# Output phase: the VectorE group body split into a centring half and a normalising half, interleaved over pairs of groups

A Trainium2 kernel in raw Bass, reviewed for correctness before it was run.

## The reference

~~~python
import numpy as np
import jax
import jax.numpy as jnp
def _softmax(x, axis=-1):
    return jax.nn.softmax(x, axis=axis)
def _gelu(x):
    return jax.nn.gelu(x, approximate=True)
def _silu(x):
    return jax.nn.silu(x)
def _sigmoid(x):
    return jax.nn.sigmoid(x)
def _layernorm(x, axis=-1, eps=1e-05):
    m = jnp.mean(x, axis=axis, keepdims=True)
    v = jnp.var(x, axis=axis, keepdims=True)
    return (x - m) / jnp.sqrt(v + eps)
def _scatter_add(tgt, idx, src, axis=0):
    return tgt.at[idx].add(src)
def _segment_sum(src, seg, n):
    return jax.ops.segment_sum(src, seg, n)
kernel_name = 'mk_gnn_preln_d1_gnn_r8_a35705'
def setup_inputs(seed: int=0):
    np.random.seed(seed)
    _w = jnp.asarray
    def _rec_inputs():
        import jax
        import jax.numpy as jnp
        _gk = jax.random.key(seed)
        x = -0.0005121 + 1.001 * jax.random.normal(jax.random.fold_in(_gk, 1), (12500, 64), jnp.float32)
        _s = jax.random.randint(jax.random.fold_in(_gk, 2), (100000,), 0, 12500, jnp.int32)
        _d = jax.random.randint(jax.random.fold_in(_gk, 3), (100000,), 0, 12500, jnp.int32)
        _loop = jnp.arange(12500, dtype=jnp.int32)
        src = jnp.concatenate([_s, _d, _loop])
        dst = jnp.concatenate([_d, _s, _loop])
        _o = jnp.argsort(dst, stable=True)
        src = src[_o]
        dst = dst[_o]
        edge_attr_32 = 0.000283511 + 1.00007 * jax.random.normal(jax.random.fold_in(_gk, 11), (212500, 32), jnp.float32)
        return (x, src, dst, edge_attr_32)
    x, src, dst, edge_attr_32 = _rec_inputs()
    def _L0_gnn_setup():
        import math
        import jax, jax.numpy as jnp
        import numpy as np
        N_NODES = 6250
        N_EDGES = 75000
        IN_CH = 64
        HEADS = 2
        C = 64
        HC = HEADS * C
        EDGE_DIM = 32
        def _layernorm(x, g, b, eps=1e-05):
            m = jnp.mean(x, axis=-1, keepdims=True)
            v = jnp.mean(jnp.square(x - m), axis=-1, keepdims=True)
            return (x - m) / jnp.sqrt(v + eps) * g + b
        key = jax.random.key(seed)
        ks = jax.random.split(key, 12)
        s = 0.05
        return {'x': jax.random.normal(ks[0], (N_NODES, IN_CH), jnp.float32), 'edge_index': jax.random.randint(ks[1], (2, N_EDGES), 0, N_NODES, dtype=jnp.int64), 'edge_attr': jax.random.normal(ks[2], (N_EDGES, EDGE_DIM), jnp.float32), 'Wq': s * jax.random.normal(ks[3], (IN_CH, HC), jnp.float32), 'bq': jnp.zeros((HC,), jnp.float32), 'Wk': s * jax.random.normal(ks[4], (IN_CH, HC), jnp.float32), 'bk': jnp.zeros((HC,), jnp.float32), 'Wv': s * jax.random.normal(ks[5], (IN_CH, HC), jnp.float32), 'bv': jnp.zeros((HC,), jnp.float32), 'We': s * jax.random.normal(ks[6], (EDGE_DIM, HC), jnp.float32), 'Wp': s * jax.random.normal(ks[7], (HC, IN_CH), jnp.float32), 'bp': jnp.zeros((IN_CH,), jnp.float32), 'ln1_g': jnp.ones((IN_CH,), jnp.float32), 'ln1_b': jnp.zeros((IN_CH,), jnp.float32), 'ln2_g': jnp.ones((IN_CH,), jnp.float32), 'ln2_b': jnp.zeros((IN_CH,), jnp.float32), 'W1': s * jax.random.normal(ks[8], (IN_CH, IN_CH), jnp.float32), 'b1': jnp.zeros((IN_CH,), jnp.float32), 'W2': s * jax.random.normal(ks[9], (IN_CH, IN_CH), jnp.float32), 'b2': jnp.zeros((IN_CH,), jnp.float32)}
    _L0_gnn_all = _L0_gnn_setup()
    _L0_gnn_in = {k: v for k, v in _L0_gnn_all.items() if k in ('Wq', 'bq', 'Wk', 'bk', 'Wv', 'bv', 'We', 'Wp', 'bp', 'ln1_g', 'ln1_b', 'ln2_g', 'ln2_b', 'W1', 'b1', 'W2', 'b2')}
    del _L0_gnn_all
    return {'x': x, 'src': src, 'dst': dst, 'edge_attr_32': edge_attr_32, 'L0_gnn_Wq': _L0_gnn_in['Wq'], 'L0_gnn_bq': _L0_gnn_in['bq'], 'L0_gnn_Wk': _L0_gnn_in['Wk'], 'L0_gnn_bk': _L0_gnn_in['bk'], 'L0_gnn_Wv': _L0_gnn_in['Wv'], 'L0_gnn_bv': _L0_gnn_in['bv'], 'L0_gnn_We': _L0_gnn_in['We'], 'L0_gnn_Wp': _L0_gnn_in['Wp'], 'L0_gnn_bp': _L0_gnn_in['bp'], 'L0_gnn_ln1_g': _L0_gnn_in['ln1_g'], 'L0_gnn_ln1_b': _L0_gnn_in['ln1_b'], 'L0_gnn_ln2_g': _L0_gnn_in['ln2_g'], 'L0_gnn_ln2_b': _L0_gnn_in['ln2_b'], 'L0_gnn_W1': _L0_gnn_in['W1'], 'L0_gnn_b1': _L0_gnn_in['b1'], 'L0_gnn_W2': _L0_gnn_in['W2'], 'L0_gnn_b2': _L0_gnn_in['b2']}
def reference(x, src, dst, edge_attr_32, L0_gnn_Wq, L0_gnn_bq, L0_gnn_Wk, L0_gnn_bk, L0_gnn_Wv, L0_gnn_bv, L0_gnn_We, L0_gnn_Wp, L0_gnn_bp, L0_gnn_ln1_g, L0_gnn_ln1_b, L0_gnn_ln2_g, L0_gnn_ln2_b, L0_gnn_W1, L0_gnn_b1, L0_gnn_W2, L0_gnn_b2):
    import jax
    import jax.numpy as jnp
    def _L0_gnn_ref(x, edge_index, edge_attr, Wq, bq, Wk, bk, Wv, bv, We, Wp, bp, ln1_g, ln1_b, ln2_g, ln2_b, W1, b1, W2, b2):
        import math
        import jax, jax.numpy as jnp
        import numpy as np
        N_NODES = 6250
        N_EDGES = 75000
        IN_CH = 64
        HEADS = 2
        C = 64
        HC = HEADS * C
        EDGE_DIM = 32
        def _layernorm(x, g, b, eps=1e-05):
            m = jnp.mean(x, axis=-1, keepdims=True)
            v = jnp.mean(jnp.square(x - m), axis=-1, keepdims=True)
            return (x - m) / jnp.sqrt(v + eps) * g + b
        n = x.shape[0]
        residual = x
        h = _layernorm(x, ln1_g, ln1_b)
        q = (h @ Wq + bq).reshape(n, HEADS, C)
        k = (h @ Wk + bk).reshape(n, HEADS, C)
        v = (h @ Wv + bv).reshape(n, HEADS, C)
        src, tgt = (edge_index[0], edge_index[1])
        e = (edge_attr @ We).reshape(-1, HEADS, C)
        qi = q[tgt]
        kj = k[src] + e
        vj = v[src] + e
        alpha = jnp.sum(qi * kj, axis=-1) / math.sqrt(C)
        amax = jax.ops.segment_max(alpha, tgt, num_segments=n)
        ex = jnp.exp(alpha - amax[tgt])
        den = jax.ops.segment_sum(ex, tgt, num_segments=n)
        a = ex / (den[tgt] + 1e-08)
        agg = jax.ops.segment_sum(a[:, :, None] * vj, tgt, num_segments=n)
        out = agg.reshape(n, HC) @ Wp + bp
        out = out + residual
        res2 = out
        o = _layernorm(out, ln2_g, ln2_b)
        o = jax.nn.gelu(o @ W1 + b1, approximate=False) @ W2 + b2
        return o + res2
    edge_index = jnp.stack([src, dst])
    h = jnp.maximum(_layernorm(x, axis=-1), 0.0)
    x = x + _L0_gnn_ref(h, edge_index, edge_attr_32, L0_gnn_Wq, L0_gnn_bq, L0_gnn_Wk, L0_gnn_bk, L0_gnn_Wv, L0_gnn_bv, L0_gnn_We, L0_gnn_Wp, L0_gnn_bp, L0_gnn_ln1_g, L0_gnn_ln1_b, L0_gnn_ln2_g, L0_gnn_ln2_b, L0_gnn_W1, L0_gnn_b1, L0_gnn_W2, L0_gnn_b2)
    return x
_drawn_inputs = setup_inputs
def setup_inputs(seed=0):
    import zlib
    import numpy as np
    out = dict(_drawn_inputs(seed))
    spreads = {'L0_gnn_bq': (0.0, 0.8),
     'L0_gnn_bk': (0.0, 0.8),
     'L0_gnn_bv': (0.0, 0.1),
     'L0_gnn_bp': (0.0, 0.1),
     'L0_gnn_ln1_g': (1.0, 0.6),
     'L0_gnn_ln1_b': (0.0, 0.54),
     'L0_gnn_ln2_g': (1.0, 0.6),
     'L0_gnn_ln2_b': (0.0, 0.8),
     'L0_gnn_b1': (0.0, 0.553),
     'L0_gnn_b2': (0.0, 0.1)}
    factors = {'L0_gnn_Wq': 5.515, 'L0_gnn_Wk': 6.644}
    for name, (base, spread) in spreads.items():
        noise = np.random.default_rng([zlib.crc32(name.encode()), seed]).standard_normal(out[name].shape)
        drawn = base * np.exp(spread * noise) if base else spread * noise
        out[name] = jnp.asarray(drawn.astype(out[name].dtype))
    for name, factor in factors.items():
        out[name] = (out[name] * factor).astype(out[name].dtype)
    return out
~~~

## The kernel before

This version passed the check below.

Parts that the change does not touch are left out, as marked.

~~~python
import numpy as np
import concourse.bass as bass
from concourse import mybir
from contextlib import ExitStack
F32 = mybir.dt.float32
I32 = mybir.dt.int32
ALU = mybir.AluOpType
ACT = mybir.ActivationFunctionType
X_AXIS = mybir.AxisListType.X
ENG = mybir.EngineType
N, C = 12500, 64
E, CE = 212500, 32
H = 2
Z = C + CE + 1
P = 128
NP, NT = 125, 100
T = 128
K = 32
G = 8
NG = K // G
CHUNKS = -(-E // (K * T))
TILES = CHUNKS * K
JB = TILES // P
PRE = 128
PADDED = PRE + TILES * T + T
LAST_TILES, LAST_ROWS = divmod(E - (TILES - G) * T, T)
R = H * K
NARROW, WIDE = 32, 128
NW = N + WIDE
BIG = 1e30
EPS = 1e-5
PARTS, PT = 4, 25
OT = 4
OGROUPS = NT // OT
FULL_P = 112
def gnn_kernel(nc, x, src, dst, edge_attr, Wq, bq, Wk, bk, Wv, bv, We, Wp, bp,
               ln1_g, ln1_b, ln2_g, ln2_b, W1, b1, W2, b2, out):
    ctx = ExitStack()
    with ctx:
        ctx.enter_context(nc.allow_non_contiguous_dma(reason="weight vectors as columns, tile ends"))
        def sb(name, shape, dt=F32):
            return ctx.enter_context(nc.sbuf_tensor(name, shape, dt))
        def sem(name):
            return ctx.enter_context(nc.semaphore(name))
        table = nc.dram_tensor("table", [N, C], F32).ap()
        h_rows = nc.dram_tensor("h_rows", [N, C], F32).ap()
        dst_pad = nc.dram_tensor("dst_pad", [1, PADDED], I32).ap()
        dst_rows = nc.dram_tensor("dst_rows", [TILES, T], F32).ap()
        src_cols = nc.dram_tensor("src_cols", [P, TILES], I32).ap()
        rel_cols = nc.dram_tensor("rel_cols", [P, TILES], F32).ap()
# ... lines 51 to 90 left out
        wvT = early(C, H * Z).rearrange("c (h n) -> c h n", h=H)
        assert taken[0] <= 2 * 1024
        wp = sb("wp", [C, H, C])
        cols = sb("cols", [C, 5])
# ... lines 95 to 124 left out
        banks = [ctx.enter_context(nc.psum_tensor(f"bank{i}", [P, 512], F32)) for i in range(8)]
# ... lines 126 to 154 left out
        SEGS = 5
# ... lines 156 to 158 left out
        with nc.Block() as block:
# ... lines 160 to 171 left out
            def _(act):
# ... lines 173 to 212 left out
                for i, (s, p) in enumerate(act_order):
                    ln_work(s, p)
                    if i % 2 == 1 and done < 8:
# ... lines 216 to 221 left out
                        if done == 4:
                            act.wait_ge(ids_c, 4)
                            act.dma_start(src_cols, src_t).then_inc(src_out, 16)
                assert done == 8
                act.wait_ge(rel_ok, 1)
                act.dma_start(rel_cols, rel_t).then_inc(lists_out, 16)
# ... lines 228 to 272 left out
            def _(dve):
# ... lines 274 to 280 left out
                nc.vector.tensor_copy(src_f, src_i).then_inc(ids_f, 1)
                def centre(frm, st, cut):
                    link(nc.vector.tensor_reduce(st, frm[:, cut, :], X_AXIS, ALU.add))
                    link(nc.vector.tensor_scalar(st, st, 1.0 / C, None, ALU.mult))
                    nc.vector.tensor_tensor(xs[:, cut, :], frm[:, cut, :], st.unsqueeze(2).broadcast_to([NP, PT, C]),
                                            ALU.subtract).then_inc(ln_dve, 1)
                def segment(s, p):
                    cut = slice(p * PT, (p + 1) * PT)
                    if s == 0:
                        dve.wait_ge(x_in[p], 32)
                        centre(xs, stat[0:NP, 0, cut], cut)
                    elif s in (1, 3):
                        dve.wait_ge(ln_act, ln_at[s - 1, p])
                        nc.vector.tensor_reduce(stat[0:NP, s, cut], hn[:, cut, :], X_AXIS, ALU.add)\
                          .then_inc(ln_dve, 1)
                    elif s == 2:
                        dve.wait_ge(ln_act, ln_at[1, p])
                        inv = stat[0:NP, 4, cut]
                        link(nc.vector.reciprocal(inv, stat[0:NP, 1, cut]))
                        nc.vector.scalar_tensor_tensor(hs[:, cut, :], xs[:, cut, :], 0.0,
                                                       inv.unsqueeze(2).broadcast_to([NP, PT, C]),
                                                       ALU.max, ALU.mult).then_inc(h_ready, 1)
                        dve.wait_ge(h_ready, p + 1)
                        centre(hs, stat[0:NP, 2, cut], cut)
                    else:
                        dve.wait_ge(ln_act, ln_at[3, p])
                        inv = stat[0:NP, 5, cut]
                        link(nc.vector.reciprocal(inv, stat[0:NP, 3, cut]))
                        nc.vector.tensor_tensor(hn[:, cut, :], xs[:, cut, :], inv.unsqueeze(2).broadcast_to([NP, PT, C]),
                                                ALU.mult).then_inc(hn_ready, 1)
                for s, p in order:
                    segment(s, p)
                dve.wait_ge(src_out, 16)
                B = TILES // 4
# ... lines 315 to 361 left out
        def slot(par, g):
            return par * NG + g
        def over_chunks(eng, first, body, last):
            c = first
            if c % 2:
                body(c, 1, c // 2)
                c += 1
            pairs = (last - c) // 2
            with eng.Fori(c // 2, c // 2 + pairs) as i:
                body(i * 2, 0, i)
                body(i * 2 + 1, 1, i)
            if c + 2 * pairs < last:
                body(last - 1, (last - 1) % 2, (last - 1) // 2)
        def edge_phase(W, TB):
            BT = 256 // W
            NB = K // BT
            PB = BT // TB
            ZB = min(4, BT)
            HB = BT // ZB
# ... lines 381 to 488 left out
            IN_SUMS, IN_SCORES, IN_SCAN = NB, NB, 14
# ... lines 490 to 579 left out
            def dve_step(dve, c, par, half, sums=True):
# ... lines 581 to 585 left out
                    if sums and b + 1 < NB:
                        dve_weights(dve, own, c - 1, b + 1)
                    if sums:
                        dve.wait_ge(scan_done, c)
                        nc.vector.memset(spare[:, :], 0.0)
                        v = windows(ENG.DVE, keys_b[:, :], b)
                    dve_scores(dve, own, c, par, half, b)
                    if sums:
                        dve_add(dve, c - 1, b, v)
                dve_scan(dve, own, c, par)
                assert own.n == (per_step if sums else IN_SCORES + IN_SCAN), own.n
            def vector(dve):
                dve_step(dve, 0, 0, 0, sums=False)
                over_chunks(dve, 1, lambda c, par, half: dve_step(dve, c, par, half), CHUNKS)
                own = Own(dve, (CHUNKS - 1) * per_step + IN_SCORES + IN_SCAN)
                dve_weights(dve, own, CHUNKS - 1, 0)
                for b in range(NB):
                    if b + 1 < NB:
                        dve_weights(dve, own, CHUNKS - 1, b + 1)
                    nc.vector.memset(spare[:, :], 0.0)
                    dve_add(dve, CHUNKS - 1, b, windows(ENG.DVE, keys_b[:, :], b))
                dve.wait_ge(acc_added, CHUNKS * NB * PB)
            return tensor, scalar, vector
        narrow_phase = edge_phase(NARROW, 2)
        wide_phase = edge_phase(WIDE, 1)
        def either(engine, builder, which):
            _, v = nc.values_load_multi_w_load_instructions(narrow_i[0:1, 0:1], engines=(engine,), min_val=0, max_val=1,
                                                            skip_runtime_bounds_check_because="a comparison's result")
            with builder.If(v[0] > 0):
                narrow_phase[which](builder)
            with builder.Else():
                wide_phase[which](builder)
        with nc.Block() as block:
            @block.gpsimd
            def _(pool):
                def gather(c, par, half):
                    for g in range(NG):
                        if g == 0:
                            wait_apart(pool, idx_in[par], half * 16 + 16)
                        if not (isinstance(c, int) and c < 2):
                            wait_apart(pool, tiles_summed, (c - 2) * K + (g + 1) * G)
                        for k in range(g * G, (g + 1) * G):
                            pool.indirect_dma_start(z[:, par * K + k, 0:C], None, table,
                                                    bass.IndirectOffsetOnAxis(ap=idx[:, par, k:k + 1], axis=0))\
                                .then_inc(gathered[slot(par, g)], 16)
                gather(0, 0, 0)
                gather(1, 1, 0)
                over_chunks(pool, 2, gather, CHUNKS)
            @block.sync
            def _(sp):
                def attrs(c, par, g):
                    cols_ = z[:, par * K + g * G:par * K + (g + 1) * G, C:C + CE]
                    first = (c * NG + g) * G * T
                    sp.dma_start(cols_, edge_attr[bass.ds(first, G * T), :].rearrange("(k p) f -> p k f", p=T))\
                      .then_inc(attrs_in[slot(par, g)], 16)
                def loads(c, par, half, last=False):
                    early = isinstance(c, int) and c < 2
                    if not early:
                        for g in range(NG):
                            sp.wait_ge(gathered[slot(par, g)], half * (16 * G))
                    sp.dma_start(idx[:, par, :], src_cols[:, bass.ds(c * K, K)]).then_inc(idx_in[par], 16)
                    if not early:
                        sp.wait_ge(scan_done, c - 1)
                    sp.dma_start(rel[:, par, :], rel_cols[:, bass.ds(c * K, K)]).then_inc(meta_in[par], 16)
                    ends = dst_pad[0, bass.ds(c * (K * T) + (PRE - 1), (K + 1) * T)].rearrange("(k e) -> k e", e=T)[:, 0:2]
                    sp.dma_start(keys[:, par, :].rearrange("a (k two) -> a k two", two=2), ends.unsqueeze(0))\
                      .then_inc(meta_in[par], 16)
                    for h in range(H):
                        sp.dma_start(drow[h * K:(h + 1) * K, par, :], dst_rows[bass.ds(c * K, K), :]).then_inc(meta_in[par], 16)
                    for g in range(NG):
                        if not early:
                            sp.wait_ge(tiles_summed, (c - 2) * K + (g + 1) * G)
                        if last and g == NG - 1:
                            k0, e0 = par * K + g * G, (TILES - G) * T
                            sp.dma_start(z[:, k0:k0 + LAST_TILES, C:C + CE],
                                         edge_attr[e0:e0 + LAST_TILES * T, :].rearrange("(k p) f -> p k f", p=T))\
                              .then_inc(attrs_in[slot(par, g)], 16)
                            sp.dma_start(z[0:LAST_ROWS, k0 + LAST_TILES, C:C + CE], edge_attr[e0 + LAST_TILES * T:E, :])\
                              .then_inc(attrs_in[slot(par, g)], 16)
                        else:
                            attrs(c, par, g)
                loads(0, 0, 0)
                loads(1, 1, 0)
                over_chunks(sp, 2, lambda c, par, half: loads(c, par, half), CHUNKS - 2)
                loads(CHUNKS - 2, 0, CHUNKS // 2 - 1)
                loads(CHUNKS - 1, 1, CHUNKS // 2 - 1, last=True)
            @block.tensor
            def _(pe):
                for q in range(NT // OT):
                    if q >= 2:
                        pe.wait_ge(hn_c, q - 1)
                    for t in range(OT):
                        last = nc.tensor.transpose(zt_ps[q % 2][0:C, t * NP:(t + 1) * NP], hn[:, q * OT + t, :], ident[0:NP, 0:NP])
                    last.then_inc(hn_t, 1)
                pe.wait_ge(w_dve, 1)
                uz, uh = unit[:, 0:Z], unit[:, Z:Z + C + 1]
                for i, (w, last_row) in enumerate(((wq, 0), (wk, 1), (wv, 2))):
                    n = C + 1 if i == 0 else Z
                    for h in range(H):
                        o = banks[3 + i][0:C, h * 128:h * 128 + n]
                        hc = slice(h * C, (h + 1) * C)
                        nc.tensor.matmul(o, w[:, hc], spread_q[:, :] if i == 0 else spread[:, :], start=True, stop=False)
                        if i:
                            nc.tensor.matmul(o, we[:, hc], spread_e[:, :], start=False, stop=False)
                        last = nc.tensor.matmul(o, bias[:, i, hc], uh if i == 0 else uz, start=False, stop=True)
                    last.then_inc(w_pe, 1)
                pe.wait_ge(w_act, 3)
                for h in range(H):
                    last = nc.tensor.matmul(banks[6][0:C + 1, h * 128:h * 128 + Z], wqT[:, h, :], wkT[:, h, :], start=True, stop=True)
                last.then_inc(w_pe, 1)
                for h in range(H):
                    last = nc.tensor.matmul(banks[7][0:Z, h * 128:h * 128 + C], wvT[:, h, :], wp[:, h, :], start=True, stop=True)
                last.then_inc(w_pe, 1)
                nc.tensor.matmul(banks[2][0:C, 0:1], w1[:, :], cols[:, 3:4], start=True, stop=True).then_inc(w_pe, 1)
                pe.wait_ge(w_act, 5)
                pe.wait_ge(hn_c, NT // OT)
                pe.wait_ge(w_dve, 2)
                pe.wait_ge(z_ones, 1)
                either(ENG.PE, pe, 0)
            @block.scalar
            def _(act):
                def columns(q):
                    act.wait_ge(hn_t, q + 1)
                    v = hnT[0:C, 0:N].rearrange("c (p t) -> c t p", t=NT)[:, q * OT:(q + 1) * OT, :]
                    nc.scalar.activation(v, zt_ps[q % 2][0:C, 0:OT * NP].rearrange("c (t p) -> c t p", p=NP), ACT.Copy)\
                      .then_inc(hn_c, 1)
                for q in range(NT // OT):
                    columns(q)
                for i, (w, n) in enumerate(((wqT, C + 1), (wkT, Z), (wvT, Z))):
                    act.wait_ge(w_pe, i + 1)
                    nc.scalar.activation(w[:, :, :], banks[3 + i][0:C, 0:256].rearrange("c (h n) -> c h n", h=H)[:, :, 0:n],
                                         ACT.Copy).then_inc(w_act, 1)
                act.wait_ge(w_pe, 4)
                nc.scalar.activation(amat[:, :, :], banks[6][0:C + 1, 0:256].rearrange("c (h n) -> c h n", h=H)[:, :, 0:Z],
                                     ACT.Copy, scale=1.0 / np.sqrt(C).item()).then_inc(w_act, 1)
                act.wait_ge(w_pe, 5)
                nc.scalar.activation(vmat[:, :, 0:C], banks[7][0:Z, 0:256].rearrange("c (h n) -> c h n", h=H)[:, :, 0:C],
                                     ACT.Copy).then_inc(w_act, 1)
                either(ENG.Activation, act, 1)
            @block.vector
            def _(dve):
                k = [0]
                def link(ins):
                    k[0] += 1
                    ins.then_inc(w_late, 1)
                    dve.wait_ge(w_late, k[0])
                nc.vector.memset(z[:, :, Z - 1:Z], 1.0).then_inc(z_ones, 1)
                link(nc.vector.memset(spread[:, :], 0.0))
                g, b = cols[:, 0:1], cols[:, 1:2]
                link(nc.vector.tensor_scalar(spread[:, 0:C], ident[0:C, 0:C], g, None, ALU.mult))
                link(nc.vector.tensor_copy(spread[:, Z - 1:Z], b))
                link(nc.vector.tensor_scalar(spread_q[:, 0:C], ident[0:C, 0:C], g, None, ALU.mult))
                link(nc.vector.tensor_copy(spread_q[:, C:C + 1], b))
                link(nc.vector.tensor_copy(spread_e[:, C:C + CE], ident[0:CE, 0:CE]))
                link(nc.vector.memset(unit[:, Z - 1:Z], 1.0))
                nc.vector.memset(unit[:, Z + C:Z + C + 1], 1.0).then_inc(w_dve, 1)
                link(nc.vector.memset(keep[:, :], -BIG))
                link(nc.vector.memset(keep2[:, :], -BIG))
                link(nc.vector.memset(carry[:, :], 0.0))
                link(nc.vector.tensor_copy(vmat[:, :, C:C + 1].rearrange("z h a -> z (h a)"),
                                           ident[0:Z, Z - 1:Z].broadcast_to([Z, H])))
                dve.wait_ge(w_pe, 6)
                link(nc.vector.tensor_tensor(b1c[:, :], banks[2][0:C, 0:1], cols[:, 4:5], ALU.add))
                nc.vector.tensor_scalar(w1[:, :], w1[:, :], cols[:, 2:3], None, ALU.mult).then_inc(w_dve, 1)
                dve.wait_ge(w_dve, 2)
                dve.wait_ge(hn_c, NT // OT)
                nc.vector.memset(acc[0:Z, :, :], 0.0).then_inc(acc_zero, 1)
                either(ENG.DVE, dve, 2)
        at = [0]
        def room(n, shape_to, np_=NP):
            v = zflat[0:np_, at[0]:at[0] + n]
            at[0] += n
            return v.rearrange(*shape_to[0:1], **shape_to[1])
        tc_ = ("p (t c) -> p t c", dict(c=C))
        GS = OT * C
        st = [room(H * OT * NP, ("z (h t p) -> z h t p", dict(h=H, t=OT)), Z) for _ in range(2)]
        hb = [room(GS, tc_) for _ in range(2)]
        xb = [room(GS, tc_) for _ in range(2)]
        oo = [room(GS, tc_) for _ in range(2)]
        ob = [room(GS, tc_) for _ in range(2)]
        assert at[0] <= 2 * K * Z
        oc = [prod[0:NP, i * GS:(i + 1) * GS].rearrange("p (t c) -> p t c", c=C) for i in range(2)]
        osq = [wmat[0:NP, 0, i * GS:(i + 1) * GS].rearrange("p (t c) -> p t c", c=C) for i in range(2)]
        fin = [wmat[0:NP, 1, i * GS:(i + 1) * GS].rearrange("p (t c) -> p t c", c=C) for i in range(2)]
        oT = [zT[0:C, 0, i * 512:i * 512 + OT * NP] for i in range(2)]
        hT = [zT[0:C, 1, i * 512:i * 512 + OT * NP] for i in range(2)]
        den = [stat[0:NP, 0:H, i * OT:(i + 1) * OT] for i in range(2)]
        den_r = [stat[0:NP, 2:2 + H, i * OT:(i + 1) * OT] for i in range(2)]
        mean = [stat[0:NP, 4, i * OT:(i + 1) * OT] for i in range(2)]
        var = [stat[0:NP, 5, i * OT:(i + 1) * OT] for i in range(2)]
        inv = [stat[0:NP, 4, 16 + i * OT:16 + (i + 1) * OT] for i in range(2)]
        hx_in = [sem(f"hx_in{i}") for i in range(2)]
        out_done = [sem(f"out_done{i}") for i in range(2)]
        st_ready, pr_ready, pr_read = sem("st_ready"), sem("pr_ready"), sem("pr_read")
        hbp_ready, xb_ready, o_ready, ox_ready = sem("hbp_ready"), sem("xb_ready"), sem("o_ready"), sem("ox_ready")
        oc_ready, sq_ready, var_ready, sd_ready, norm_ready = (sem("oc_ready"), sem("sq_ready"), sem("var_ready"),
                                                               sem("sd_ready"), sem("norm_ready"))
        oT_ps, oT_sb, hid_ps, hid_sb, y_ps, fin_ready = (sem("oT_ps"), sem("oT_sb"), sem("hid_ps"), sem("hid_sb"),
                                                         sem("y_ps"), sem("fin_ready"))
        dve_c = sem("dve_c")
        LINKS = 7
        with nc.Block() as block:
            @block.sync
            def _(sp):
                def load(g, s):
                    for v, to in ((h_v, hb[s]), (x_v, xb[s])):
                        node_dma(sp, to, v[:, bass.ds(g * OT, OT), :], hx_in[s])
                def store(g, s):
                    sp.wait_ge(fin_ready, g + 1)
                    node_dma(sp, out_v[:, bass.ds(g * OT, OT), :], fin[s], out_done[s])
                load(0, 0)
                load(1, 1)
                with sp.Fori(0, OGROUPS // 2 - 1) as i:
                    for s in range(2):
                        sp.wait_ge(ox_ready, i * 2 + (s + 1))
                        load(i * 2 + (s + 2), s)
                        store(i * 2 + s, s)
                sp.wait_ge(ox_ready, OGROUPS - 2)
                load(OGROUPS - 1, 0)
                store(OGROUPS - 3, 0)
                store(OGROUPS - 2, 1)
                store(OGROUPS - 1, 0)
                sp.wait_ge(out_done[0], (OGROUPS + 1) // 2 * 32)
                sp.wait_ge(out_done[1], OGROUPS // 2 * 32)
            @block.scalar
            def _(act):
                def stage(g, s, i):
                    if not isinstance(g, int) or g > 1:
                        act.wait_ge(pr_ready, g - 1)
                    v = acc[0:Z, :, 0:N].rearrange("z h (p t) -> z h t p", t=NT)[:, :, bass.ds(g * OT, OT), :]
                    for h in range(H):
                        last = nc.scalar.activation(st[s][:, h], v[:, h], ACT.Copy)
                        last.then_inc(st_ready, 1)
                def deviation(g, s):
                    act.wait_ge(oc_ready, g + 1)
                    nc.scalar.activation(osq[s], oc[s], ACT.Square).then_inc(sq_ready, 1)
                    act.wait_ge(var_ready, g + 1)
                    nc.scalar.activation(var[s], var[s], ACT.Sqrt, bias=eps_col[0:NP, :], scale=1.0 / C).then_inc(sd_ready, 1)
                def transposed(g, s):
                    act.wait_ge(oT_ps, g + 1)
                    nc.scalar.activation(oT[s], banks[4][0:C, 0:OT * NP], ACT.Copy).then_inc(oT_sb, 1)
                def hidden(g, s):
                    act.wait_ge(hid_ps, g + 1)
                    nc.scalar.activation(hT[s], banks[5][0:C, 0:OT * NP], ACT.Gelu, bias=b1c[:, :]).then_inc(hid_sb, 1)
                def pair(g, i):
                    stage(g + 1, 0, i)
                    deviation(g, 1)
                    if not (isinstance(g, int) and g == OGROUPS - 2):
                        stage(g + 2, 1, i)
                    deviation(g + 1, 0)
                    transposed(g, 1)
                    transposed(g + 1, 0)
                    hidden(g, 1)
                    hidden(g + 1, 0)
                stage(0, 0, 0)
                stage(1, 1, 0)
                deviation(0, 0)
                transposed(0, 0)
                hidden(0, 0)
                with act.Fori(0, OGROUPS // 2 - 1) as i:
                    pair(i * 2 + 1, i)
                pair(OGROUPS - 2, 0)
            @block.gpsimd
            def _(pool):
                def body(g, s, i):
                    pool.wait_ge(hx_in[s], i * 64 + 64)
                    nc.gpsimd.tensor_tensor(hb[s], hb[s], rows[0:NP, 0, :].unsqueeze(1).broadcast_to([NP, OT, C]), ALU.add)\
                      .then_inc(hbp_ready, 1)
                    nc.gpsimd.tensor_tensor(xb[s], xb[s], rows[0:NP, 1, :].unsqueeze(1).broadcast_to([NP, OT, C]), ALU.add)\
                      .then_inc(xb_ready, 1)
                    pool.wait_ge(o_ready, g + 1)
                    pool.wait_ge(xb_ready, g + 1)
                    if not isinstance(g, int) or g > 1:
                        pool.wait_ge(fin_ready, g - 1)
                    nc.gpsimd.tensor_tensor(ob[s], oo[s], xb[s], ALU.add).then_inc(ox_ready, 1)
                body(0, 0, 0)
                body(1, 1, 0)
                with pool.Fori(1, OGROUPS // 2) as i:
                    body(i * 2, 0, i)
                    body(i * 2 + 1, 1, i)
                body(OGROUPS - 1, 0, OGROUPS // 2)
            @block.tensor
            def _(pe):
                def project(g, s):
                    pe.wait_ge(st_ready, g * H + H)
                    if not (isinstance(g, int) and g < 2):
                        pe.wait_ge(pr_read, g * H - H)
                    for h in range(H):
                        for t in range(OT):
                            last = nc.tensor.matmul(banks[2 * s + h][0:NP, t * (C + 1):(t + 1) * (C + 1)], st[s][:, h, t, :], vmat[:, h, :],
                                                    start=True, stop=True)
                    last.then_inc(pr_ready, 1)
                def turn(g, s):
                    wait_apart(pe, norm_ready, g + 1)
                    if not (isinstance(g, int) and g == 0):
                        wait_apart(pe, oT_sb, g)
                    for t in range(OT):
                        last = nc.tensor.transpose(banks[4][0:C, t * NP:(t + 1) * NP], oc[s][:, t, :], ident[0:NP, 0:NP])
                    last.then_inc(oT_ps, 1)
                def hidden(g, s):
                    wait_apart(pe, oT_sb, g + 1)
                    if not (isinstance(g, int) and g == 0):
                        wait_apart(pe, hid_sb, g)
                    nc.tensor.matmul(banks[5][0:C, 0:OT * NP], w1[:, :], oT[s], start=True, stop=True).then_inc(hid_ps, 1)
                def mlp_out(g, s):
                    pe.wait_ge(hid_sb, g + 1)
                    if not (isinstance(g, int) and g < 2):
                        pe.wait_ge(fin_ready, g - 1)
                    for t in range(OT):
                        last = nc.tensor.matmul(banks[6 + s][0:NP, t * C:(t + 1) * C], hT[s][:, t * NP:(t + 1) * NP], w2[:, :],
                                                start=True, stop=True)
                    last.then_inc(y_ps, 1)
                def pair(g):
                    project(g + 1, 0)
                    turn(g, 1)
                    hidden(g, 1)
                    if not (isinstance(g, int) and g == OGROUPS - 2):
                        project(g + 2, 1)
                    turn(g + 1, 0)
                    mlp_out(g, 1)
                    hidden(g + 1, 0)
                    mlp_out(g + 1, 0)
                project(0, 0)
                project(1, 1)
                turn(0, 0)
                hidden(0, 0)
                mlp_out(0, 0)
                with pe.Fori(0, OGROUPS // 2 - 1) as i:
                    pair(i * 2 + 1)
                pair(OGROUPS - 2)
            @block.vector
            def _(dve):
                def body(g, s, i):
                    n = [0]
                    def link(ins):
                        n[0] += 1
                        ins.then_inc(dve_c, 1)
                        dve.wait_ge(dve_c, g * LINKS + n[0])
                    dve.wait_ge(pr_ready, g + 1)
                    pr = [banks[2 * s + h][0:NP, 0:OT * (C + 1)].rearrange("p (t c) -> p t c", c=C + 1) for h in range(H)]
                    for h in range(H):
                        link(nc.vector.tensor_scalar(den[s][:, h, :], pr[h][:, :, C], 1e-8, None, ALU.add))
                    link(nc.vector.reciprocal(den_r[s], den[s]))
                    if not (isinstance(g, int) and g < 2):
                        dve.wait_ge(ox_ready, g - 1)
                        dve.wait_ge(oT_ps, g - 1)
                    for h, to in enumerate((oo[s], oc[s])):
                        nc.vector.tensor_tensor(to, pr[h][:, :, 0:C], den_r[s][:, h, :].unsqueeze(2).broadcast_to([NP, OT, C]),
                                                ALU.mult).then_inc(pr_read, 1)
                    dve.wait_ge(pr_read, g * H + H)
                    link(nc.vector.tensor_tensor(oo[s], oo[s], oc[s], ALU.add))
                    dve.wait_ge(hbp_ready, g + 1)
                    nc.vector.tensor_tensor(oo[s], oo[s], hb[s], ALU.add).then_inc(o_ready, 1)
                    dve.wait_ge(o_ready, g + 1)
                    link(nc.vector.tensor_reduce(mean[s], oo[s], X_AXIS, ALU.add))
                    link(nc.vector.tensor_scalar(mean[s], mean[s], 1.0 / C, None, ALU.mult))
                    nc.vector.tensor_tensor(oc[s], oo[s], mean[s].unsqueeze(2).broadcast_to([NP, OT, C]), ALU.subtract)\
                      .then_inc(oc_ready, 1)
                    dve.wait_ge(sq_ready, g + 1)
                    nc.vector.tensor_reduce(var[s], osq[s], X_AXIS, ALU.add).then_inc(var_ready, 1)
                    dve.wait_ge(sd_ready, g + 1)
                    link(nc.vector.reciprocal(inv[s], var[s]))
                    nc.vector.tensor_tensor(oc[s], oc[s], inv[s].unsqueeze(2).broadcast_to([NP, OT, C]), ALU.mult)\
                      .then_inc(norm_ready, 1)
                    assert n[0] == LINKS, n[0]
                def finish(g, s, i):
                    dve.wait_ge(y_ps, g + 1)
                    dve.wait_ge(ox_ready, g + 1)
                    if not (isinstance(g, int) and g < 2):
                        dve.wait_ge(out_done[s], i * 32)
                    nc.vector.tensor_tensor(fin[s], banks[6 + s][0:NP, 0:OT * C].rearrange("p (t c) -> p t c", c=C), ob[s],
                                            ALU.add).then_inc(fin_ready, 1)
                body(0, 0, 0)
                body(1, 1, 0)
                finish(0, 0, 0)
                body(2, 0, 1)
                finish(1, 1, 0)
                with dve.Fori(1, OGROUPS // 2) as i:
                    body(i * 2 + 1, 1, i)
                    finish(i * 2, 0, i)
                    body(i * 2 + 2, 0, i)
                    finish(i * 2 + 1, 1, i)
                finish(OGROUPS - 1, 0, OGROUPS // 2)
    return nc
_INS = ["x", "src", "dst", "edge_attr_32"] + [
    "L0_gnn_" + n for n in ("Wq", "bq", "Wk", "bk", "Wv", "bv", "We", "Wp", "bp", "ln1_g", "ln1_b", "ln2_g", "ln2_b",
                            "W1", "b1", "W2", "b2")]
def kernel(**inputs):
    import concourse.bacc as _bacc
    from concourse.bass_utils import run_bass_kernel_spmd as _run
    nc = _bacc.Bacc("TRN2", target_bir_lowering=False, num_devices=1)
    arrays, args = {}, []
    for name in _INS:
        a = np.ascontiguousarray(inputs[name])
        arrays[f"in_{name}"] = a
        args.append(nc.dram_tensor(f"in_{name}", a.shape, mybir.dt.from_np(a.dtype), kind="ExternalInput").ap())
    out = nc.dram_tensor("out_0", (N, C), F32, kind="ExternalOutput").ap()
    gnn_kernel(nc, *args, out)
    return _run(nc, [arrays], core_ids=[0]).results[0]["out_0"]
~~~

## The change

The last phase handles 25 groups of four node columns, and VectorE used to wait inside each group for ScalarE's square and square root. The change splits the body into `centre` and `normalise`. It centres two groups back to back and puts the finishing adds of the previous pair between the halves, so that ScalarE's work on the deviations is hidden. `inv_ready` replaces one of the counted links, so `LINKS` drops to 6, and `finish` now receives its `out_done` target directly.

~~~diff
--- before.py
+++ after.py
@@ -782,9 +782,10 @@
                                                                sem("sd_ready"), sem("norm_ready"))
         oT_ps, oT_sb, hid_ps, hid_sb, y_ps, fin_ready = (sem("oT_ps"), sem("oT_sb"), sem("hid_ps"), sem("hid_sb"),
                                                          sem("y_ps"), sem("fin_ready"))
         dve_c = sem("dve_c")
-        LINKS = 7
+        LINKS = 6
+        inv_ready = sem("inv_ready")
         with nc.Block() as block:
             @block.sync
             def _(sp):
                 def load(g, s):
@@ -914,9 +915,9 @@
                     pair(i * 2 + 1)
                 pair(OGROUPS - 2)
             @block.vector
             def _(dve):
-                def body(g, s, i):
+                def centre(g, s):
                     n = [0]
                     def link(ins):
                         n[0] += 1
                         ins.then_inc(dve_c, 1)
@@ -940,33 +941,46 @@
                     link(nc.vector.tensor_reduce(mean[s], oo[s], X_AXIS, ALU.add))
                     link(nc.vector.tensor_scalar(mean[s], mean[s], 1.0 / C, None, ALU.mult))
                     nc.vector.tensor_tensor(oc[s], oo[s], mean[s].unsqueeze(2).broadcast_to([NP, OT, C]), ALU.subtract)\
                       .then_inc(oc_ready, 1)
+                    assert n[0] == LINKS, n[0]
+                def normalise(g, s):
                     dve.wait_ge(sq_ready, g + 1)
                     nc.vector.tensor_reduce(var[s], osq[s], X_AXIS, ALU.add).then_inc(var_ready, 1)
                     dve.wait_ge(sd_ready, g + 1)
-                    link(nc.vector.reciprocal(inv[s], var[s]))
+                    nc.vector.reciprocal(inv[s], var[s]).then_inc(inv_ready, 1)
+                    dve.wait_ge(inv_ready, g + 1)
                     nc.vector.tensor_tensor(oc[s], oc[s], inv[s].unsqueeze(2).broadcast_to([NP, OT, C]), ALU.mult)\
                       .then_inc(norm_ready, 1)
-                    assert n[0] == LINKS, n[0]
                 def finish(g, s, i):
                     dve.wait_ge(y_ps, g + 1)
                     dve.wait_ge(ox_ready, g + 1)
                     if not (isinstance(g, int) and g < 2):
-                        dve.wait_ge(out_done[s], i * 32)
+                        dve.wait_ge(out_done[s], i)
                     nc.vector.tensor_tensor(fin[s], banks[6 + s][0:NP, 0:OT * C].rearrange("p (t c) -> p t c", c=C), ob[s],
                                             ALU.add).then_inc(fin_ready, 1)
-                body(0, 0, 0)
-                body(1, 1, 0)
+                centre(0, 0)
+                normalise(0, 0)
+                centre(1, 1)
+                centre(2, 0)
                 finish(0, 0, 0)
-                body(2, 0, 1)
+                normalise(1, 1)
+                normalise(2, 0)
+                centre(3, 1)
+                centre(4, 0)
                 finish(1, 1, 0)
-                with dve.Fori(1, OGROUPS // 2) as i:
-                    body(i * 2 + 1, 1, i)
-                    finish(i * 2, 0, i)
-                    body(i * 2 + 2, 0, i)
-                    finish(i * 2 + 1, 1, i)
-                finish(OGROUPS - 1, 0, OGROUPS // 2)
+                finish(2, 0, 32)
+                normalise(3, 1)
+                normalise(4, 0)
+                with dve.Fori(2, OGROUPS // 2) as i:
+                    centre(i * 2 + 1, 1)
+                    centre(i * 2 + 2, 0)
+                    finish(i * 2 - 1, 1, i * 32 - 32)
+                    finish(i * 2, 0, i * 32)
+                    normalise(i * 2 + 1, 1)
+                    normalise(i * 2 + 2, 0)
+                finish(OGROUPS - 2, 1, OGROUPS // 2 * 32 - 32)
+                finish(OGROUPS - 1, 0, OGROUPS // 2 * 32)
     return nc
 _INS = ["x", "src", "dst", "edge_attr_32"] + [
     "L0_gnn_" + n for n in ("Wq", "bq", "Wk", "bk", "Wv", "bv", "We", "Wp", "bp", "ln1_g", "ln1_b", "ln2_g", "ln2_b",
                             "W1", "b1", "W2", "b2")]
~~~

## The check

The check is the build for the chip, then a run in the instruction-level simulator with its race detector on. The run must end, and the outputs must be finite and agree with the reference within bounds. The ways it can end:

A. it passes
B. a data race: two accesses to the same memory (SBUF, PSUM or DRAM) that nothing orders, a PSUM bank conflict among them
C. a semaphore race: a wait that different increments can meet, or an increment or clear that is not ordered with a wait and can change what the wait sees
D. deadlock or hang: instructions wait on each other for ever, whether the build finds the cycle, the simulator stops, or the run times out
E. NaN or inf turns up in an output or on the way
F. wrong values: finite, but they differ from the reference by more than the check allows
G. a read of memory that was never written or still holds another tile's data, or an access out of bounds
H. the build refuses the kernel: no space, an operand or instruction that the hardware rules do not allow, or a check of the builder such as low-precision accumulation
I. the chip stops the program with an error

## The review, before the run

Only VectorE's order and its own link counts change. The other four engines keep their programs, so the main risk is a wait cycle.

**New VectorE order.** The order is centre 0, normalise 0, centre 1, centre 2, finish 0, normalise 1, normalise 2, centre 3, centre 4, finish 1, finish 2, normalise 3, normalise 4. Each loop trip then runs centre 2i+1, centre 2i+2, finish 2i-1, finish 2i and the two normalises. The old order ran finish 1 before body 3.

**Place of least trust: centre 4 ahead of finish 1.** `centre(4, 0)` keeps `dve.wait_ge(hbp_ready, g + 1)`, so it needs `hbp_ready` at 5. That increment comes from GpSimd's `body(4)`.

- GpSimd runs in program order, so `body(3)` must end first. Before it overwrites `ob[1]`, it executes `pool.wait_ge(fin_ready, g - 1)`, which is `fin_ready` at 2.
- `fin_ready` reaches 2 only in `finish(1, 1, 0)`, which VectorE issues after centre 4. The cycle is centre 4 → Pool body 4 → Pool body 3 → finish 1 → centre 4.
- A second cycle runs through SP, whose order is load 2, store 0, load 3, store 1, load 4. `store(1, 1)` begins with `sp.wait_ge(fin_ready, g + 1)`, again 2. Load 4 is issued after it, while Pool `body(4)` waits for `hx_in[0]` at 2*64+64 = 192. Loads 0 and 2 give only 128.

In the old order, `fin_ready` was already 2 when body 3 started, so neither cycle existed. The steady loop has the same fault: centre 6 precedes finish 3, while Pool's body 5 wants `fin_ready` at 4.

**Does anything stop the run earlier?**
- Centre 2 ahead of finish 0 is safe. Load 2 waits only for `ox_ready` at 1, and Pool bodies 0 and 1 have no `fin_ready` wait.
- Centre 3 needs `hbp_ready` at 4. Pool body 2 waits for `fin_ready` at 1, and load 3 follows store 0. Finish 0 comes before both.
- TensorE reaches project 2 through `hid_sb` at 1. It reaches project 3 through `oT_sb` at 2, after ScalarE's deviation 2, and both normalises precede centre 3. Project 4 needs stage 4, and mlp_out 2 needs `fin_ready` at 1. All of these are met.
- At the stop, VectorE waits on `hbp_ready` 5, Pool and SP on `fin_ready` 2, TensorE on `norm_ready` 4 and ScalarE on `var_ready` 4. Nothing can move.

**Counts found sound.**
- Links in `centre`: two denominators, one reciprocal, one add, one reduce and one scale make 6, equal to `LINKS`.
- `inv_ready` is raised once per group in order, and its wait `g + 1` matches. It orders the reciprocal before the multiply, as the Trainium skill's VectorE page requires for a same-engine read after write.
- `out_done`: finish 2 waits for 32, finish 3 for 32, finish 4 for 64, finish 23 for 352 and finish 24 for 384. Each equals the earlier stores of that slot times 32.

**Buffers found sound up to the stop.**
- `oc[s]` and `oo[s]` are rewritten only after `oT_ps` and `ox_ready` reach g-1.
- `osq[s]` and `var[s]` are protected, because normalise g precedes centre g+2 and ScalarE waits for `oc_ready`.
- `mean`, `inv`, `den` and `var` lie in separate ranges of `stat`.
- Banks 0 to 3 are guarded by `pr_read`, banks 4 and 5 by `oT_sb` and `hid_sb`, and banks 6 and 7 by `fin_ready`.

**Shapes and numerics.** Operands, dtypes and arithmetic are the same as before, and the loop-variable expressions are of a kind already used.

Chances: A 2%, B 2%, C 1%, D 92%, E 0.5%, F 1%, G 0.5%, H 0.5%, I 0.5%.

Forecast: D

## The result

The version deadlocked.

~~~text
DeadlockException: Deadlock detected!
simulate(): machine quiescent with 11 timeline(s) still parked — deadlock:
  core 0 I-11140: parked on SemWait { wait: SyncWait { sync_type: semaphore, id: 189, ant_name: Some("var_ready"), wait_mode: sem_ge_reg, wait_value: None, wait_reg: Some("Activation_tmp_11121") }, receive_overhead_ns: 8 }
  core 0 I-11235: parked on SemWait { wait: SyncWait { sync_type: semaphore, id: 197, ant_name: Some("fin_ready"), wait_mode: sem_ge_reg, wait_value: None, wait_reg: Some("Pool_tmp_11217") }, receive_overhead_ns: 35 }
  core 0 I-11236: parked on DeviceAcquire { device: Engine { engine: Pool, component: WAIT_STAGE }, role: OTHER, parts: DeviceParts { mask: 65535, mode: 0 } }
  core 0 I-11305: parked on SemWait { wait: SyncWait { sync_type: semaphore, id: 191, ant_name: Some("norm_ready"), wait_mode: sem_ge_reg, wait_value: None, wait_reg: Some("PE_tmp_11286") }, receive_overhead_ns: 12 }
  core 0 I-11534: parked on SemWait { wait: SyncWait { sync_type: semaphore, id: 183, ant_name: Some("hbp_ready"), wait_mode: sem_ge_imm, wait_value: Some(5), wait_reg: None }, receive_overhead_ns: 7 }
  core 0 I-11536: parked on DeviceAcquire { device: Engine { engine: DVE, component: WAIT_STAGE }, role: OTHER, parts: DeviceParts { mask: 65535, mode: 0 } }
  core 0 I-11538: parked on DeviceAcquire { device: Engine { engine: DVE, component: WAIT_STAGE }, role: OTHER, parts: DeviceParts { mask: 65535, mode: 0 } }
  core 0 I-11540: parked on DeviceAcquire { device: Engine { engine: DVE, component: WAIT_STAGE }, role: OTHER, parts: DeviceParts { mask: 65535, mode: 0 } }
  core 0 I-11542: parked on DeviceAcquire { device: Engine { engine: DVE, component: WAIT_STAGE }, role: OTHER, parts: DeviceParts { mask: 65535, mode: 0 } }
  core 0 I-12263: parked on SemWait { wait: SyncWait { sync_type: semaphore, id: 197, ant_name: Some("fin_ready"), wait_mode: sem_ge_reg, wait_value: None, wait_reg: Some("SP_tmp_11020") }, receive_overhead_ns: 0 }
  core 0 I-12268: parked on DeviceAcquire { device: Engine { engine: Activation, component: WAIT_STAGE }, role: OTHER, parts: DeviceParts { mask: 65535, mode: 0 } }
  Core 0: DVE waits for PL, PL waits for DVE.
  The program has branches, so an instruction said to be still to come may never run.
  Core 0: DVE is stuck at I-11534 (TensorTensor, kernel.py:939): hbp_ready (Sem183) is 4 and must be >= 5. PL I-11215 (TensorTensor, kernel.py:853) adds 1 on each pass of its loop, and PL is stuck in that loop at I-11235; 2 more instructions would add to it.
[cut]
~~~

## The repair

A later version passed the same check. Against the failing version:

~~~diff
--- before.py
+++ after.py
@@ -960,27 +960,27 @@
                                             ALU.add).then_inc(fin_ready, 1)
                 centre(0, 0)
                 normalise(0, 0)
                 centre(1, 1)
                 centre(2, 0)
                 finish(0, 0, 0)
                 normalise(1, 1)
                 normalise(2, 0)
                 centre(3, 1)
+                finish(1, 1, 0)
                 centre(4, 0)
-                finish(1, 1, 0)
                 finish(2, 0, 32)
                 normalise(3, 1)
                 normalise(4, 0)
                 with dve.Fori(2, OGROUPS // 2) as i:
                     centre(i * 2 + 1, 1)
+                    finish(i * 2 - 1, 1, i * 32 - 32)
                     centre(i * 2 + 2, 0)
-                    finish(i * 2 - 1, 1, i * 32 - 32)
                     finish(i * 2, 0, i * 32)
                     normalise(i * 2 + 1, 1)
                     normalise(i * 2 + 2, 0)
                 finish(OGROUPS - 2, 1, OGROUPS // 2 * 32 - 32)
                 finish(OGROUPS - 1, 0, OGROUPS // 2 * 32)
     return nc
 _INS = ["x", "src", "dst", "edge_attr_32"] + [
     "L0_gnn_" + n for n in ("Wq", "bq", "Wk", "bk", "Wv", "bv", "We", "Wp", "bp", "ln1_g", "ln1_b", "ln2_g", "ln2_b",
                             "W1", "b1", "W2", "b2")]
~~~

## Which parts matter

Each of these was run through the same check:

- only the part of the repair at lines 969 to 970 (from `centre(4, 0)`) of the failing version: deadlocked, as before
- only the part of the repair at lines 976 to 977 (from `centre(i * 2 + 2, 0)`) of the failing version: deadlocked, as before

## Why

**Positions in code order**

The waiter is VectorE at `centre(4, 0)`. That call contains `dve.wait_ge(hbp_ready, g + 1)`, a wait for 5 when g is 4. In VectorE's program `finish(1, 1, 0)` comes directly after it, and `finish` is the only code that raises `fin_ready`.

The holder is GpSimd. Its program runs body 0, body 1, then body 2 and body 3 in the first loop trip, then body 4. Each body raises `hbp_ready` near its start. Near its end it waits for `pool.wait_ge(fin_ready, g - 1)` when g is above 1.

**The cycle**

- VectorE waits for the fifth increment of `hbp_ready`, which is the first add of GpSimd's body 4.
- Body 4 cannot begin until body 3 ends. With g = 3, body 3 waits for `fin_ready` at 2.
- VectorE has issued only `finish(0, 0, 0)`, so `fin_ready` is 1. The second increment stands behind the instruction at which VectorE is parked.

The tool reports "hbp_ready (Sem183) is 4 and must be >= 5", "DVE waits for PL, PL waits for DVE", and a Pool instruction parked on `fin_ready`. The value 4 shows that body 3 has done its first add, so GpSimd is parked later in body 3.

SyncE closes a second loop. Its order is load 2, store 0, load 3, store 1, load 4, and `store` begins with `sp.wait_ge(fin_ready, g + 1)`. Store 1 therefore also needs 2. Body 4 needs load 4 through `pool.wait_ge(hx_in[s], i * 64 + 64)`. The SP entry parked on `fin_ready` fits this.

The entries on `var_ready` and `norm_ready` are consequences. ScalarE and TensorE wait for group 3's `normalise`, which is later in VectorE's order.

**The rule behind it**

Both chains give one condition: `finish(c - 3)` must precede `centre(c)` on VectorE, for c of 3 or more. Centre 3 after finish 0 satisfies it. Centre 4 before finish 1 does not. In the loop, `centre(i * 2 + 2, 0)` came before `finish(i * 2 - 1, 1, i * 32 - 32)`. At i = 2 that puts centre 6 before finish 3, while GpSimd's body 5 waits for `fin_ready` at 4.

**The repair**

It has two moves. `finish(1, 1, 0)` goes ahead of `centre(4, 0)`, and the loop's `finish(i * 2 - 1, ...)` goes ahead of `centre(i * 2 + 2, 0)`.

Each move alone still deadlocked, so both are needed. With the head move alone, the loop's order still breaks the rule at centre 6. With the loop move alone, VectorE still meets centre 4 first. Together they satisfy the rule for every group, and the check passed. This is a cure: no wait was dropped or lowered, and the order now satisfies both chains.

The new `inv_ready` semaphore, `LINKS = 6` and the direct `out_done` targets are unchanged by the repair and are not part of the fault.

**Not settled**

The printed result of the two partial runs is only that they deadlocked, so where each stopped comes from the code. Several awaited values are held in registers and not printed. Whether deeper buffering of `hb`, `xb` and `ob` would allow the original order was not run.

## On a chip

The chip would hang too, because the cycle follows from each engine's program order and its semaphore waits, whatever the timing. The Trainium skill's "Debugging Trainium Hangs" page lists an unsatisfiable set of semaphore waits as a usual cause of kernel hangs, and says the run then ends at the execution timeout. No chip run is shown.

## The review in hindsight

The forecast was right in letter and mechanism. The deciding step was to follow `dve.wait_ge(hbp_ready, g + 1)` at g = 4 back through GpSimd's program order. Body 4 needs body 3 to end, and "`fin_ready` reaches 2 only in `finish(1, 1, 0)`, which VectorE issues after centre 4."

The review also found SyncE's second chain through store 1 and load 4. It named the same defect in the steady loop, "centre 6 precedes finish 3", which agrees with the run in which the head move alone still deadlocked.

Its account of the stop gives the right semaphore for every parked engine. The value 5 for `hbp_ready` is printed by the tool. The values for the other engines come from the code, since the tool shows them only as registers. No real flaw was found in its argument.

## What to carry to other kernels

When one engine's work is reordered and the others keep their programs, list each wait that crosses engines and follow it back through the producer's own program order. A producer that signals early in one body may still be held at the end of the body before, by a wait on the engine that was moved. Write the result as a distance between groups, here `finish(c - 3)` before `centre(c)`, and test it on the prologue and on the loop separately, because here each of them deadlocked the kernel without the other.
